# A change to a kernel

A Trainium2 kernel in raw Bass. Each change is traced through the code before it is run; then its result is given, and at the end why.

## The inputs

The reference program's inputs, by name, type and shape:

~~~text
L0_attn_hidden_states: float32 [1, 1024, 512]
L0_attn_Wq: float32 [4096, 512]
L0_attn_bq: float32 [4096]
L0_attn_Wk: float32 [1024, 512]
L0_attn_bk: float32 [1024]
L0_attn_Wv: float32 [1024, 512]
L0_attn_bv: float32 [1024]
L0_attn_Wo: float32 [512, 4096]
L0_attn_M: float32 [8, 128, 128]
L0_attn_z: float32 [8, 128]
L0_ffn_ln_w: float32 [512]
L0_ffn_gate_w: float32 [1792, 512]
L0_ffn_up_w: float32 [1792, 512]
L0_ffn_down_w: float32 [512, 1792]
L1_attn_Wqkv: float32 [512, 544]
L1_attn_Wo: float32 [512, 512]
L1_ffn_base_W: float32 [512, 512]
L1_ffn_gate_W: float32 [28, 512]
L1_ffn_lora_A: float32 [28, 8, 512]
L1_ffn_lora_B: float32 [28, 512, 8]
~~~

## The kernel

This version passes the check below. Parts that the changes do not touch are left out, as marked.

~~~python
from contextlib import ExitStack
import numpy as np
import concourse.bass as bass
from concourse import mybir
F32 = mybir.dt.float32
F32R = mybir.dt.float32r
BF16 = mybir.dt.bfloat16
U32 = mybir.dt.uint32
ALU = mybir.AluOpType
ACT = mybir.ActivationFunctionType
X = mybir.AxisListType.X
P = 128
S = 1024
HID = 512
NT = S // P
# ... lines 16 to 20 left out
INNER = 1792
NJ = INNER // P
RMS_EPS = 1e-5
HALF = 4
# ... lines 25 to 33 left out
STK = 64
# ... lines 35 to 123 left out
        for step, after, place in (("turn0", 0, 4), ("norm0", 1, 2), ("turn1", 1, 4), ("norm1", 2, 2), ("turn2", 2, 4),
                                   ("high", 3, 1), ("low", 3, 3), ("project0", 4, 0), ("project1", 4, 1),
                                   ("project2", 4, 2), ("project3", 4, 3), ("stats", 5, 1), ("apply", 6, 0)):
            slots[enter[t] + after][4][place].append((t, step))
        for step, after, place in (("stats3", -1, 1), ("norm3", 0, 0), ("turn3", 0, 4), ("high3", 1, 1), ("low3", 1, 3)):
# ... lines 129 to 131 left out
def build(nc, A, out):
    ctx = ExitStack()
    with ctx:
# ... lines 135 to 160 left out
        shift_t = sb("shift_t", [STK, 2, P], F32R)
# ... lines 162 to 207 left out
        silu = at("silu", c_at, 58, [P, 2, HALF * P])
        hid = at("hid", c_at, 62, [P, 2, HALF * P])
        hid_hi = at("hid_hi", c_at, 66, [P, 2, HALF * P], F32R)
        hid_lo = at("hid_lo", c_at, 70, [P, 2, HALF * P], F32R)
# ... lines 212 to 215 left out
        qs = at("qs", c_at, 106, [P, 2, H1, STK], F32R)
        qt = at("qt", c_at, 0, [P, PAIRS, S], F32R)
        kt = at("kt", c_at, 64, [P, 2, S], F32R)
        ks = at("ks", c_at, 72, [P, 2, 2, STK], F32R)
# ... lines 220 to 232 left out
        psum = ctx.enter_context(nc.psum_tensor("psum", [P, 8, BANK], F32))
        TR = [psum[:, b, :] for b in (6, 7, 6, 4)]
        Q0, SIGT, Y0 = psum[:, 0:2, :], psum[:, 2:4, :], [psum[:, 4, :], psum[:, 5, :]]
        GATE, UP, Y1 = psum[:, 0, :], psum[:, 1, :], psum[:, 2:6, :]
        QP, KVP, STKT = [psum[:, 0, :], psum[:, 1, :]], psum[:, 7, 0:2 * D1], [psum[:, 4, :], psum[:, 5, :]]
# ... lines 238 to 249 left out
        pre_var, pre_rstd, nx_ready, tr_done, nt_hi_ready, nt_ready = (
            sems(n, PHASES) for n in ("pre_var", "pre_rstd", "nx_ready", "tr_done", "nt_hi_ready", "nt_ready"))
        nx_unscaled = sem("nx_unscaled")
        y_done, post_var, post_rstd, delta_ready, x_ready = (
            sems(n, PHASES) for n in ("y_done", "post_var", "post_rstd", "delta_ready", "x_ready"))
# ... lines 255 to 262 left out
        wf_hi_ready, wf_ready, g_done, u_done, silu_ready, hid_f_ready, hid_hi_ready, hid_ready, down_done = map(
            sem, ("wf_hi_ready", "wf_ready", "g_done", "u_done", "silu_ready", "hid_f_ready", "hid_hi_ready",
                  "hid_ready", "down_done"))
# ... lines 266 to 268 left out
        qkv_done, q_hi_ready, k_hi_ready, v_ready, qs_ready, ks_ready, pads_ready, qs_bias = map(
            sem, ("qkv_done", "q_hi_ready", "k_hi_ready", "v_ready", "qs_ready", "ks_ready", "pads_ready", "qs_bias"))
        ktr_done, kt_ready, qtr_done, qt_act, qt_dve = map(sem, ("ktr_done", "kt_ready", "qtr_done", "qt_act", "qt_dve"))
# ... lines 272 to 292 left out
        def cols(t):
            return slice(t * P, (t + 1) * P)
        def tile_transpose(p, t):
            if p in (1, 2):
                return mt_hi[:, :, cols(t)], mt_lo[:, :, cols(t)]
            if p == 3:
                return qt[:, 0:KC, cols(t)], qt[:, KC:2 * KC, cols(t)]
            return nt_hi[:, t % 2], nt_lo[:, t % 2]
        def delta_of(p, t):
            if p == 1 and t % HALF >= 2:
                return nx[:, 1, t % 2, :]
            return (delta3 if p == 3 else delta)[:, t % 2, :]
        def f32(ap):
            return ap.bitcast(F32)
        block = ctx.enter_context(nc.Block())
        @block.sync
        def _(sp):
# ... lines 310 to 329 left out
            for c in range(2 * NJ):
# ... lines 331 to 335 left out
                sp.dma_start(wf_raw[:, c % RAW_BUFS, :], A["wf"][c % NJ]).then_inc(wf_in[c % RAW_BUFS], 16)
                if c == 4:
                    sp.wait_ge(y_done[0], NT)
                    sp.dma_start(wkv_raw[:], A["wkv"]).then_inc(wkv_in, 16)
                    sp.dma_start(qbias[:].rearrange("p t h b -> p t (h b)"), A["c_qbias"]).then_inc(tab_in, 16)
            for t in range(NT):
                sp.wait_ge(shift_t_ready, t + 1)
                for p in range(2):
                    for part in range(2):
                        row = STK * p + BIAS_ROWS - 2 + part
                        src = (2 * p + part) * PAIRS
                        sp.dma_start(f32(qt[row:row + 1, :, cols(t)]), f32(shift_t[src:src + PAIRS, t % 2, :]))\
                          .then_inc(shift_in[t % 2], 16)
                if t == 1:
                    sp.wait_ge(qs_bias, 2 * NT)
                    sp.wait_ge(ktr_done, NT)
# ... lines 352 to 364 left out
            for t in range(NT):
                sp.wait_ge(x_ready[3], t + 1)
                sp.dma_start(out[0, cols(t), :], x[:, t, :]).then_inc(out_sem, 16)
            sp.wait_ge(out_sem, 16 * NT)
        @block.vector
        def _(dve):
# ... lines 371 to 375 left out
            def stats(kind, i, src, ready):
                link(dve.bn_stats(bn[:, kind, i, :], src))
                link(dve.bn_aggr(mv[:, kind, i, :], bn[:, kind, i, :]))
                v = mv[:, kind, i, 1:2]
                if kind == 0 and i // NT == 1:
                    ins = dve.tensor_scalar(ve[:, kind, i:i + 1], v, 1.0 + RMS_EPS, LN_EPS * RMS_EPS, ALU.mult, ALU.add)
                else:
                    ins = dve.tensor_scalar(ve[:, kind, i:i + 1], v, LN_EPS, None, ALU.add)
                ins.then_inc(ready, 1)
            def pre_stats(p, t):
                if p == 0:
                    dve.wait_ge(x_in[t], 16)
                else:
                    dve.wait_ge(x_ready[p - 1], t + 1)
                stats(0, p * NT + t, x[:, t, :], pre_var[p])
            def pre_norm(p, t):
                i = p * NT + t
                dve.wait_ge(pre_rstd[p], t + 1)
                if t >= 2:
                    dve.wait_ge(tr_done[p], t - 1)
                dve.tensor_scalar(nx[:, int(p == 1), t % 2, :], x[:, t, :], mv[:, 0, i, 0:1], rstd[:, 0, i:i + 1],
                                  ALU.subtract, ALU.mult).then_inc(nx_unscaled if p == 1 else nx_ready[p], 1)
            def pre_lo(p, t):
                hi, lo = tile_transpose(p, t)
                dve.wait_ge(nt_hi_ready[p], t + 1)
# ... lines 401 to 407 stand in the diff
                dve.tensor_tensor(wq_lo[:, k, :], wq_raw[:, k, :], f32(wq_hi[:, k, :]), ALU.subtract)\
                   .then_inc(wq_ready, 1)
            def wo_sum(h):
                dve.wait_ge(wo0_in[h % WO_BUFS], 16 * (h // WO_BUFS + 1))
                if h >= 2:
                    dve.wait_ge(wsum_lo_ready, h - 1)
                dve.tensor_reduce(wsum[:, 0], wo0_raw[:, h % WO_BUFS].rearrange("p g n -> p n g"), X, ALU.add)\
                   .then_inc(wsum_ready[0], 1)
            def wo_low(h):
                dve.wait_ge(wsum_hi_ready, h + 1)
                if h >= 2:
                    dve.wait_ge(mw_done, h - 1)
                dve.tensor_tensor(wsum_lo[:, h % 2], wsum[:, h % 2], f32(wsum_hi[:, h % 2]), ALU.subtract)\
                   .then_inc(wsum_lo_ready, 1)
            def mw_low(h):
                dve.wait_ge(mw_hi_ready, h + 1)
                dve.tensor_tensor(mw_lo[:, h, :], Y0[h % 2], f32(mw_hi[:, h, :]), ALU.subtract).then_inc(mw_ready, 1)
            def q_bias(t):
                dve.wait_ge(q0_done, t + 1)
                if t == 0:
                    dve.wait_ge(bz_in, 32)
                if t:
                    dve.wait_ge(q0_exp, t)
                    dve.wait_ge(q0_relu, t)
# ... lines 432 to 442 left out
                dve.reciprocal(den[:, t, 2, :], den[:, t, 1, :]).then_inc(den_ready, 1)
            def sig_low(t):
                dve.wait_ge(sigt_hi_ready, t + 1)
                dve.tensor_tensor(sigt_lo[:], SIGT.rearrange("p a (h n) -> p (a h) n", h=H0 // 2), f32(sigt_hi[:]),
                                  ALU.subtract).then_inc(sigt_ready, 1)
            def hidden(c):
                dve.wait_ge(silu_ready, c + 1)
                dve.wait_ge(u_done, c + 1)
                if c >= 2:
                    dve.wait_ge(hid_ready, c - 1)
                dve.tensor_tensor(hid[:, c % 2, :], silu[:, c % 2, :], UP, ALU.mult).then_inc(hid_f_ready, 1)
            def hidden_low(c):
                dve.wait_ge(hid_hi_ready, c + 1)
                dve.tensor_tensor(hid_lo[:, c % 2, :], hid[:, c % 2, :], f32(hid_hi[:, c % 2, :]), ALU.subtract)\
                   .then_inc(hid_ready, 1)
            pre_stats(0, 0)
            pre_norm(0, 0)
            pre_stats(0, 1)
            wq_low(0)
            pre_lo(0, 0)
            pre_norm(0, 1)
            for k in range(1, KC):
                wq_low(k)
            pre_lo(0, 1)
# ... lines 467 to 480 stand in the diff
                        wo_sum(h)
                for h in range(first, min(first + 2, last)):
                    wo_low(h)
                if first + 2 < last and first % 2 == 0:
                    wo_sum(first + 2)
                if i == 0:
                    dve.wait_ge(mask_in, 16)
                    dve.tensor_copy(masks[:], mask_raw[:]).then_inc(mask_ready, 1)
                if i < NT:
                    q_bias(i)
                if i + 2 < NT:
                    pre_norm(0, i + 2)
                if i < NT:
                    sigma(i)
                for h in range(first, last):
                    mw_low(h)
                    if h + 2 < last:
                        wo_low(h + 2)
                if 2 <= i:
                    post_stats(0, i - 2, Y0[i % 2])
                if 3 <= i:
                    pre_lo(1, i - 3)
                if i + 2 < NT:
                    pre_lo(0, i + 2)
                if i < NT:
                    denominator(i)
            def y1(t):
                return Y1[:, t % HALF, :]
# ... lines 509 to 525 stand in the diff
                if 0 <= turned + 2 < HALF:
# ... lines 527 to 534 stand in the diff
                dve.scalar_tensor_tensor(s[:, :, QLO:QLO + D1], QP[t % 2].rearrange("p (h d) -> p h d", d=D1), SCALE,
                                         f32(s[:, :, QHI:QHI + D1]), ALU.mult, ALU.subtract).then_inc(qs_ready, 1)
            def k_low(t):
                dve.wait_ge(k_hi_ready, t + 1)
                for r in range(2):
                    ins = dve.tensor_tensor(ks[:, t % 2, r, QHI + D1:QLO], KVP[:, 0:D1],
                                            f32(ks[:, t % 2, r, QHI:QHI + D1]), ALU.subtract)
                    ins.then_inc(ks_ready, 1)
            def q_turned(t):
                for g in (1, 3):
                    dve.wait_ge(qtr_done, 4 * t + g + 1)
                    dve.tensor_copy(qt[:, 4 * g:4 * g + 4, cols(t)],
                                    STKT[g % 2].rearrange("p (j n) -> p j n", j=4)).then_inc(qt_dve, 1)
            def row_maxima(t, n):
                b = t % 2
                use = s1_base[t] + n
                if n < len(pieces[t]):
                    q, j, nh, k0, kw, part = pieces[t][n]
                    dve.wait_ge(s1_done, use + 1)
                    if n == 0 and t >= 2:
                        dve.wait_ge(shift_ready, t - 1)
                    dve.tensor_reduce(rowmax[:, b, part, q, j:j + nh],
                                      s1_bank(use)[:, 0:nh * kw].rearrange("p (h k) -> p h k", h=nh), X, ALU.max)\
                       .then_inc(s1_read, 1)
                    if n < len(pieces[t]) - 1:
                        return
                    dve.wait_ge(s1_read, use + 1)
                    m = rowmax[:, b, 0, :]
                    if (t + 1) * P > BANK:
                        link(dve.tensor_tensor(wshift[:, b, 0, :], rowmax[:, b, 0, :], rowmax[:, b, 1, :], ALU.max))
                        m = wshift[:, b, 0, :]
                    link(dve.tensor_tensor(wshift[:, b, 1, :], w0[:, t, :], m, ALU.subtract))
                    w = wshift[:, b, 1, :]
                    link(dve.tensor_copy(shift[:, b, :, 0, :].bitcast(F32R), w))
                    dve.tensor_tensor(shift[:, b, :, 1, :], w, shift[:, b, :, 0, :], ALU.subtract)\
                       .then_inc(shift_ready, 1)
                else:
                    dve.wait_ge(s1_done, use + 1)
                    if t >= 2:
                        dve.wait_ge(shift_in[b], 64 * (t // 2))
                    dve.tensor_copy(shift_t[:, b, :], s1_bank(use)[0:STK, 0:P]).then_inc(s1_read, 1)
# ... lines 576 to 592 stand in the diff
                if step in ("norm0", "norm1"):
                    q = int(step == "norm1")
                    dve.wait_ge(bg_o, 2 * t + q + 1)
                    o = BG.rearrange("p (i g v) -> p i g v", i=4, g=4)
                    r = rsum[:, t % 2, q, :].rearrange("p (i g) -> p i g", i=4)
                    link(dve.reciprocal(r, o[:, :, :, D1]))
                    to = attn.rearrange("p (g i q d) -> p i g q d", g=4, i=4, q=2)[:, :, :, q, :]
                    dve.tensor_tensor(to, o[:, :, :, 0:D1], r.unsqueeze(3).broadcast_to([P, 4, 4, D1]), ALU.mult)\
                       .then_inc(bg_o_read, 1)
                elif step == "low":
                    dve.wait_ge(at_hi_ready, t + 1)
                    dve.tensor_tensor(at_lo, BG.rearrange("p (k n) -> p k n", k=KC), f32(at_hi), ALU.subtract)\
                       .then_inc(bg_a_read, 1)
                elif step == "stats":
                    post_stats(2, t, BG)
                elif step == "stats3":
                    pre_stats(3, t)
                elif step == "norm3":
                    pre_norm(3, t)
                elif step == "low3":
                    pre_lo(3, t)
            def gates(t):
                dve.wait_ge(l3_done, t + 1)
                l = logit[:, t % 2, :]
                link(dve.tensor_copy(l, L3[t % 2][:, 0:NE]))
# ... lines 618 to 661 left out
        def _(act):
            def split_hi(dst, src, sem_, scale=1.0):
                act.activation(dst, src, ACT.Copy, scale=scale).then_inc(sem_, 1)
            def pre_hi(p, t):
                hi, _ = tile_transpose(p, t)
                act.wait_ge(tr_done[p], t + 1)
                if p == 0 and t >= 2:
                    act.wait_ge(q0_done, t - 1)
                split_hi(hi, TR[p].rearrange("p (k n) -> p k n", k=KC), nt_hi_ready[p])
            def post_apply(p, t, y):
                i = p * NT + t
                act.wait_ge(post_rstd[p], t + 1)
                if p == 1:
                    if t >= HALF:
                        act.wait_ge(x_ready[p], t - HALF + 1)
                elif t >= 2:
                    act.wait_ge(x_ready[p], t - 1)
                act.activation(delta_of(p, t), y, ACT.Identity, bias=mv[:, 1, i, 0:1],
                               scale=rstd[:, 1, i:i + 1]).then_inc(delta_ready[p], 1)
            act.wait_ge(wq_in[0], 16)
            split_hi(wq_hi[:, 0, :], wq_raw[:, 0, :], wq_hi_ready)
            pre_hi(0, 0)
# ... lines 684 to 686 left out
            pre_hi(0, 1)
            act.wait_ge(m_in, 16)
            split_hi(m_hi[:], m_raw[:], m_hi_ready)
            def sig_high(t):
                act.wait_ge(sigt_done, t + 1)
                if t:
                    act.wait_ge(y_done[0], t)
                split_hi(sigt_hi[:], SIGT.rearrange("p a (h n) -> p (a h) n", h=H0 // 2), sigt_hi_ready)
            def weight_hi(c):
                act.wait_ge(wf_in[c % RAW_BUFS], 16 * (c // RAW_BUFS + 1))
                if c >= WBUFS:
                    act.wait_ge(down_done, c - WBUFS + 1)
# ... lines 699 to 706 left out
            for i in range(NT + 2):
                if 2 <= i:
                    sig_high(i - 2)
                if 1 <= i <= NT:
                    act.wait_ge(den_ready, i)
                    for h in range(H0):
                        w = slice(h * D0, (h + 1) * D0)
                        s = sig[:, (i - 1) % 2, w]
                        ins = act.activation(s, s, ACT.Copy, scale=den[:, i - 1, 2, h:h + 1])
                    ins.then_inc(sig_scaled, 1)
                first, last = (HEADS_AT[i], HEADS_AT[i + 1]) if i < 3 else (0, 0)
                def wsum_high(h):
                    act.wait_ge(wsum_ready[h % 2], h // 2 + 1)
                    if h >= 2:
                        act.wait_ge(mw_done, h - 1)
                    split_hi(wsum_hi[:, h % 2], wsum[:, h % 2], wsum_hi_ready)
                for h in range(first, min(first + 2, last)):
                    wsum_high(h)
                if i < NT:
                    act.wait_ge(q0_ready, i + 1)
                    if i:
                        act.wait_ge(sig_ready, i)
                    act.activation(e0[:], q0[:], ACT.Exp).then_inc(q0_exp, 1)
                    act.activation(q0[:], q0[:], ACT.Relu).then_inc(q0_relu, 1)
                for h in range(first, last):
                    act.wait_ge(mw_done, h + 1)
                    split_hi(mw_hi[:, h, :], Y0[h % 2], mw_hi_ready)
                    if h + 2 < last:
# ... lines 735 to 741 stand in the diff
                if i + 2 < NT:
                    pre_hi(0, i + 2)
                if 2 <= i:
                    post_apply(0, i - 2, Y0[i % 2])
                if i == NT:
                    weight_hi(1)
# ... lines 748 to 755 stand in the diff
                    pre_hi(2, c - NJ - 4)
                act.wait_ge(hid_f_ready, c + 1)
# ... lines 758 to 763 stand in the diff
                if c == NJ:
                    for t in range(HALF):
                        post_apply(1, t, Y1[:, t, :])
# ... lines 767 to 782 stand in the diff
                    act.activation(vals[:, t, 0:D1], KVP[:, D1:2 * D1], ACT.Copy).then_inc(v_ready, 1)
                    act.activation(kk[:, :, QHI:QHI + D1], KVP[:, 0:D1].unsqueeze(1).broadcast_to([P, 2, D1]), ACT.Copy)\
                       .then_inc(act_step, 1)
# ... lines 786 to 791 stand in the diff
                                       STKT[g % 2].rearrange("p (j n) -> p j n", j=4), ACT.Copy).then_inc(qt_act, 1)
                if t < NT:
                    s = qs[:, t % 2, :, :]
                    if t >= 2:
                        act.wait_ge(qtr_done, 4 * (t - 1))
                    q = QP[t % 2].rearrange("p (h d) -> p h d", d=D1)
# ... lines 798 to 805 stand in the diff
                    if t:
                        act.wait_ge(bg_o, 2 * t)
                    act.activation(o_sb[:], PV, ACT.Copy).then_inc(o_read, 1)
                elif step == "high":
                    act.wait_ge(bg_a, t + 1)
                    if t:
                        act.wait_ge(y_done[2], t)
                    split_hi(at_hi, BG.rearrange("p (k n) -> p k n", k=KC), at_hi_ready)
                elif step == "apply":
                    post_apply(2, t, BG)
                elif step == "high3":
                    pre_hi(3, t)
            def experts(e):
                i = e // 2
                if e % 2 == 0:
                    if i < NT:
                        act.wait_ge(gap_ready, i + 1)
                        act.activation(prob[:, i, 1:2], prob[:, i, 0:1], ACT.Exp).then_inc(gap_exp, 1)
                else:
                    if 1 <= i <= NT:
                        t = i - 1
                        act.wait_ge(ht_done, t + 1)
                        if t >= 2:
                            act.wait_ge(y_done[3], t - 1)
                        split_hi(ht_hi[:, t % 2], HT[0:ER // 2, :].rearrange("p (c n) -> p c n", c=2), ht_hi_ready)
# ... lines 831 to 847 left out
        def _(pool):
# ... lines 849 to 871 left out
            def add(p, t):
                pool.wait_ge(delta_ready[p], t + 1)
# ... lines 874 to 876 left out
            pool.memset(vals[:, :, D1:D1 + 1], 1.0).then_inc(pads_ready, 1)
            pre_scale(0, 0)
            pre_scale(0, 1)
            def weight_lo(c):
                pool.wait_ge(wf_hi_ready, c + 1)
                b, r = c % WBUFS, c % RAW_BUFS
                pool.tensor_tensor(wf_lo[:, b, :], wf_raw[:, r, :], f32(wf_hi[:, b, :]), ALU.subtract)\
                    .then_inc(wf_ready, 1)
            def wo_sum(h):
                b = h % WO_BUFS
                pool.wait_ge(wo0_in[b], 16 * (h // WO_BUFS + 1))
                w = wo0_raw[:, b]
                pool.tensor_tensor(w[:, 0:2], w[:, 0:2], w[:, 2:4], ALU.add).then_inc(wo_half, 1)
                pool.wait_ge(wo_half, h // 2 + 1)
                if h >= 2:
                    pool.wait_ge(wsum_lo_ready, h - 1)
                pool.tensor_tensor(wsum[:, 1], w[:, 0], w[:, 1], ALU.add).then_inc(wsum_ready[1], 1)
            pool.wait_ge(m_hi_ready, 1)
            pool.tensor_tensor(m_lo[:], m_raw[:], f32(m_hi[:]), ALU.subtract).then_inc(m_ready, 1)
            for i in range(NT + 2):
                for h in range(HEADS_AT[min(i, 3)], HEADS_AT[min(i + 1, 3)]):
                    if h % 2:
                        wo_sum(h)
                if 3 <= i:
                    pre_scale(1, i - 3)
                if i + 2 < NT:
                    pre_scale(0, i + 2)
                if 3 <= i:
                    weigh(i - 3)
                if i < NT:
                    pool.wait_ge(sig_ready, i + 1)
# ... lines 908 to 920 stand in the diff
                    weigh(NT - 1)
                if c >= 2:
                    weight_lo(c)
                if c == NJ + 1:
                    for t in range(HALF):
                        post_scale(1, t)
                if 0 <= c - NJ - 2 < HALF:
                    add(1, c - NJ - 2)
                if 9 <= c < 9 + KC:
                    k = c - 9
                    pool.wait_ge(wkv_hi_ready, k + 1)
                    pool.tensor_tensor(wkv_lo[:, k], wkv_raw[:, k], f32(wkv_hi[:, k]), ALU.subtract)\
                        .then_inc(wkv_ready, 1)
                if c == 9 + KC:
                    pool.memset(f32(qs[:, :, :, QLO + D1:STK]), 0.0).then_inc(pads_ready, 1)
                if 0 <= c - NJ - 4 < HALF:
                    pre_scale(2, c - NJ - 4)
# ... lines 938 to 943 stand in the diff
                add(1, t)
            for t in range(NT):
                b = t % 2
                if t >= 2:
                    pool.wait_ge(qtr_done, 4 * (t - 1))
                    pool.wait_ge(ktr_done, t - 1)
                if t == 0:
                    pool.wait_ge(tab_in, 64)
                pool.tensor_copy(qs[:, b, :, 0:BIAS_ROWS], qbias[:, t]).then_inc(qs_bias, 1)
                pool.tensor_copy(ks[:, b, :, 0:BIAS_ROWS],
                                 kbias[:, t, :].unsqueeze(1).broadcast_to([P, 2, BIAS_ROWS])).then_inc(qs_bias, 1)
                if 1 <= t <= HALF:
                    pre_scale(2, t + HALF - 1)
            pool.wait_ge(wo1_in, 16)
            pool.wait_ge(qkv_done, NT)
            pool.tensor_copy(wo1_hi[:], wo1_raw[:]).then_inc(wo1_hi_ready, 1)
            pool.wait_ge(wo1_hi_ready, 1)
            pool.tensor_tensor(wo1_lo[:], wo1_raw[:], f32(wo1_hi[:]), ALU.subtract).then_inc(wo1_ready, 1)
            def expert_weights(k):
                pool.wait_ge(we_in[k % 2], 16 * (k // 2 + 1))
                pool.tensor_copy(we_hi[:, k, :], we_raw[:, k % 2, :]).then_inc(we_hi_ready, 1)
                pool.wait_ge(we_hi_ready, k + 1)
                pool.tensor_tensor(we_lo[:, k, :], we_raw[:, k % 2, :], f32(we_hi[:, k, :]), ALU.subtract)\
                    .then_inc(we_ready, 1)
# ... lines 968 to 989 left out
        def _(pe):
# ... lines 991 to 994 left out
            def turn(dst, src):
                return pe.transpose(dst, src, ident[:])
            def pre_turn(p, t):
                pe.wait_ge(nx_ready[p], t + 1)
                if t:
                    pe.wait_ge(nt_ready[p], t)
                for k in range(KC):
                    ins = turn(TR[p][:, k * P:(k + 1) * P], nx[:, int(p == 1), t % 2, k * P:(k + 1) * P])
                ins.then_inc(tr_done[p], 1)
            def gate_up(c, part):
                b = c % WBUFS
                tok = slice(c // NJ * HALF * P, (c // NJ + 1) * HALF * P)
                pe.wait_ge(wf_ready, c + 1)
                if c % NJ == 0:
                    pe.wait_ge(nt_ready[1], HALF * (c // NJ + 1))
                dst, start, free, done = ((GATE, GW, silu_ready, g_done), (UP, UW, hid_f_ready, u_done))[part]
                if c:
                    pe.wait_ge(free, c)
                else:
                    pe.wait_ge(q0_ready, NT)
                for k in range(KC):
                    w = slice(start + k * P, start + (k + 1) * P)
                    pe.matmul(dst, wf_hi[:, b, w], mt_hi[:, k, tok], start=(k == 0), stop=False)
                    pe.matmul(dst, wf_hi[:, b, w], mt_lo[:, k, tok], start=False, stop=False)
                    ins = pe.matmul(dst, wf_lo[:, b, w], mt_hi[:, k, tok], start=False, stop=(k == KC - 1))
                ins.then_inc(done, 1)
            pe.wait_ge(id_in, 16)
            pre_turn(0, 0)
            pre_turn(0, 1)
            for i in range(NT + 2):
                if i < NT:
                    pe.wait_ge(nt_ready[0], i + 1)
                    if i:
                        pe.wait_ge(q0_ready, i)
                    for n in range(2):
                        for k in range(KC):
                            if i == 0 and n == 0:
                                pe.wait_ge(wq_ready, k + 1)
                            w = slice(n * HID, (n + 1) * HID)
                            ins = product(Q0[:, n, :], nt_hi[:, i % 2, k], nt_lo[:, i % 2, k],
                                          wq_hi[:, k, w], wq_lo[:, k, w], k == 0, k == KC - 1)
                    ins.then_inc(q0_done, 1)
                if i < 3:
                    if i == 0:
                        pe.wait_ge(m_ready, 1)
                    for h in range(HEADS_AT[i], HEADS_AT[i + 1]):
                        pe.wait_ge(wsum_lo_ready, h + 1)
                        if h >= 2:
# ... lines 1043 to 1053 stand in the diff
                    if t == 0:
                        pe.wait_ge(mw_ready, H0)
                    if t >= 2:
                        pe.wait_ge(delta_ready[0], t - 1)
                    for h in range(H0):
                        ins = product(Y0[t % 2], sigt_hi[:, h], sigt_lo[:, h], mw_hi[:, h], mw_lo[:, h],
                                      h == 0, h == H0 - 1)
                    ins.then_inc(y_done[0], 1)
                if 3 <= i:
                    pre_turn(1, i - 3)
                if i + 2 < NT:
                    pre_turn(0, i + 2)
                if 1 <= i <= NT:
                    t = i - 1
                    pe.wait_ge(sig_scaled, t + 1)
                    if t:
                        pe.wait_ge(sigt_ready, t)
# ... lines 1071 to 1078 stand in the diff
                w = slice(DW, DW + HID)
                for m in range(HALF):
                    if c == NJ:
# ... lines 1082 to 1102 stand in the diff
                dst = s1_bank(use)
                if use >= s1_base[2] + S1_BUFS:
                    pe.wait_ge(s1_read, use - S1_BUFS + 1)
                elif use >= s1_base[2]:
                    pe.wait_ge(s1_read, s1_base[2])
                elif use >= 2:
                    pe.wait_ge(s1_read, use - 1)
                if n == len(pieces[t]):
                    pe.wait_ge(shift_ready, t + 1)
                    pe.transpose(dst[0:STK, 0:P], shift[:, t % 2].rearrange("p q s j -> p (q s j)"), ident[:])\
                      .then_inc(s1_done, 1)
                    return
                q, j, nh, k0, kw, part = pieces[t][n]
                diagonal = k0 + kw == (t + 1) * P
                for i in range(nh):
                    ins = pe.matmul(dst[:, i * kw:(i + 1) * kw], qt[:, j + i, cols(t)], kt[:, q, k0:k0 + kw],
                                    start=(i == 0), stop=not diagonal, skip_group_check=True)
                if diagonal:
                    ins = pe.matmul(dst[:, 0:nh * kw].rearrange("p (h k) -> p h k", h=nh)[:, :, kw - P:kw],
                                    masks[:, 0, :], masks[:, 1, :].unsqueeze(1).broadcast_to([P, nh, P]),
                                    start=False, stop=True, skip_group_check=True)
                ins.then_inc(s1_done, 1)
# ... lines 1125 to 1154 stand in the diff
                            pe.wait_ge(qt_act, 2 * u + 1)
                        if g == 3:
                            pe.wait_ge(qt_dve, 2 * u + 1)
                        for j in range(4):
                            pair = 4 * g + j
# ... lines 1160 to 1167 stand in the diff
                    last = early[t][-1][0]
                    pe.wait_ge(qt_act, 2 * (last + 1))
                    pe.wait_ge(qt_dve, 2 * (last + 1))
                for item in early[t]:
                    s1_item(*item)
            def s2_piece(use, t, kb, p, g):
                dst = s2_bank(use)
                if use < last_use + 2:
                    if use >= S2_BUFS:
                        pe.wait_ge(p_ready, use - S2_BUFS + 1)
                elif use < last_use + 4:
                    pe.wait_ge(s1_read, s1_base[NT - 1] + len(pieces[NT - 1]) + 1)
                else:
                    pe.wait_ge(p_ready, use - 4 + 1)
                diagonal = kb == t
                ins = pe.matmul(dst, kt[:, p, cols(kb)], qt[:, 4 * g:4 * g + 4, cols(t)],
                                start=True, stop=not diagonal, skip_group_check=True)
                if diagonal:
                    ins = pe.matmul(dst, masks[:, 0, :], masks[:, 2, :].unsqueeze(1).broadcast_to([P, 4, P]),
                                    start=False, stop=True, skip_group_check=True)
                ins.then_inc(s2_done, 1)
            def values(batch, t, kb, p):
                pe.wait_ge(p_ready, 4 * batch + 4)
                if kb == 0 and p == 0 and t:
                    pe.wait_ge(o_read, t)
# ... lines 1193 to 1197 left out
            def back(t, step):
                if step in ("turn0", "turn1"):
                    q = int(step == "turn1")
                    if q == 0:
                        pe.wait_ge(o_read, t + 1)
                        if t:
                            pe.wait_ge(delta_ready[2], t)
                        if turned3_before[t]:
                            pe.wait_ge(nt_ready[3], turned3_before[t])
                    else:
                        pe.wait_ge(bg_o_read, 2 * t + 1)
                    for i in range(4):
                        ins = turn(BG[:, i * P:(i + 1) * P], o_sb[:, q, i * P:(i + 1) * P])
                    ins.then_inc(bg_o, 1)
                elif step == "turn2":
                    pe.wait_ge(bg_o_read, 2 * t + 2)
                    for k in range(KC):
                        ins = turn(BG[:, k * P:(k + 1) * P], attn[:, k * P:(k + 1) * P])
                    ins.then_inc(bg_a, 1)
                elif step[:-1] == "project":
# ... lines 1218 to 1223 left out
                    if k == KC - 1:
                        ins.then_inc(y_done[2], 1)
                elif step == "turn3":
                    pe.wait_ge(delta_ready[2], projected_before[t])
                    pre_turn(3, t)
            def experts(e):
                i = e // 2
                if e % 2 == 0 and i < NT:
                    pe.wait_ge(nt_ready[3], i + 1)
# ... lines 1233 to 1241 left out
                    if i >= 4:
                        pe.wait_ge(delta_ready[3], i - 3)
                    for k in range(KC):
                        product(O3[i % 4], hi[:, k], lo[:, k], we_hi[:, k, 0:HID], we_lo[:, k, 0:HID], k == 0, False)
                if e % 2 and 2 <= i < NT + 2:
# ... lines 1247 to 1253 left out
                    ins.then_inc(y_done[3], 1)
                if e % 2 and 1 <= i <= NT:
# ... lines 1256 to 1259 left out
                    for c in range(2):
                        ins = turn(HT[0:ER // 2, c * P:(c + 1) * P], hs[:, t % 2, c * (ER // 2):(c + 1) * (ER // 2)])
                    ins.then_inc(ht_done, 1)
            pe.wait_ge(qt_act, 2 * NT)
# ... lines 1264 to 1284 left out
def layouts(i):
# ... lines 1286 to 1288 left out
    gate, up = (i[f"L0_ffn_{n}_w"].reshape(NJ, P, KC, P).transpose(0, 3, 2, 1).reshape(NJ, P, KC * P)
                for n in ("gate", "up"))
    down = i["L0_ffn_down_w"].T.reshape(NJ, P, HID)
# ... lines 1292 to 1319 left out
~~~

## The check

Each version is built for the chip and then run in the instruction-level simulator with its race detector on. The run must end, and the outputs must be finite and agree with the reference within bounds. A version can fail by a data race, a semaphore race, a deadlock, NaN or inf, wrong values, a read of memory that it has not written, or a refusal by the build. The simulator fills memory that was never written with NaN and refuses most reads of bytes that still belong to an earlier tile. The race detector takes semaphore waits and drains, with what follows from them, as order. Queue order serves between TensorE's matmuls and transposes, except in the row-tile case below; on another engine it does not order a compute instruction's write after an earlier compute instruction's read, whatever the distance. It also counts as data races, when nothing orders them, two engines on one PSUM bank and 32-partition quadrant, reads included; two matmuls from different row tiles of one tiling mode into one bank and quadrant; and two Pool instructions in which different Q7 cores both read or both write the same 16 partitions, the cores being counted from each operand's start partition. A wait on an engine's compute instruction covers its earlier compute instructions. Most reads of SBUF or PSUM bytes last written under another tensor's name are refused, padding included.

## Change 1, to the kernel above

~~~diff
--- before.py
+++ after.py
@@ -401,7 +401,7 @@
                 dve.tensor_tensor(lo, TR[p].rearrange("p (k n) -> p k n", k=KC), f32(hi), ALU.subtract)\
                    .then_inc(nt_ready[p], 1)
             def post_stats(p, t, y):
-                dve.wait_ge(y_done[p], t + 1 if p != 1 else t // HALF + 1)
+                dve.wait_ge(y_done[p], t + 1)
                 stats(1, p * NT + t, y, post_var[p])
             def wq_low(k):
                 dve.wait_ge(wq_hi_ready, k + 1)
@@ -467,14 +467,14 @@
             for i in range(NT + 2):
                 if 2 <= i:
                     sig_low(i - 2)
+                if i == NT + 1:
+                    hidden(0)
                 if 3 <= i:
                     pre_stats(1, i - 3)
                 if i + 2 < NT:
                     pre_stats(0, i + 2)
                 if 3 <= i:
                     pre_norm(1, i - 3)
-                if i == NT:
-                    hidden(0)
                 first, last = (HEADS_AT[i], HEADS_AT[i + 1]) if i < 3 else (0, 0)
                 for h in range(first, min(first + 2, last)):
                     if h % 2 == 0:
@@ -509,17 +509,17 @@
             hidden_low(0)
             for c in range(1, 2 * NJ):
                 turned = c - NJ - 4
+                hidden(c)
                 if c == 1:
                     pre_stats(1, NT - 1)
-                    pre_norm(1, NT - 1)
-                hidden(c)
-                if c == 1:
-                    pre_lo(1, NT - 1)
                 if 0 <= turned + 1 < HALF:
                     pre_norm(2, turned + 1)
                 if 0 <= turned < HALF:
                     pre_lo(2, turned)
                 hidden_low(c)
+                if c == 1:
+                    pre_norm(1, NT - 1)
+                    pre_lo(1, NT - 1)
                 if c == NJ:
                     for t in range(HALF):
                         post_stats(1, t, y1(t))
@@ -527,8 +527,6 @@
                     pre_stats(2, turned + 2)
             for t in range(HALF, NT):
                 post_stats(1, t, y1(t))
-            for p in range(2):
-                dve.memset(f32(kt[STK * (1 - p):STK * (2 - p), p, :]), 0.0).then_inc(pads_ready, 1)
             def q_low(t):
                 dve.wait_ge(q_hi_ready, t + 1)
                 s = qs[:, t % 2, :, :]
@@ -576,17 +574,18 @@
                     dve.wait_ge(s1_read, use + 1)
                     dve.sem_inc(shift_t_ready, 1)
             for t in range(NT + 1):
+                if 1 <= t <= HALF:
+                    pre_stats(2, t + HALF - 1)
+                if 2 <= t <= HALF + 1:
+                    pre_lo(2, t + HALF - 2)
                 if t < NT:
                     k_low(t)
                 if t >= 1:
                     q_turned(t - 1)
                 if 1 <= t <= HALF:
-                    pre_stats(2, t + HALF - 1)
+                    pre_norm(2, t + HALF - 1)
                 if t < NT:
                     q_low(t)
-                if 1 <= t <= HALF:
-                    pre_norm(2, t + HALF - 1)
-                    pre_lo(2, t + HALF - 1)
                 for item in early[t]:
                     row_maxima(*item)
             def back(t, step):
@@ -735,7 +734,7 @@
                         wsum_high(h + 2)
                 if i == NT - 1:
                     weight_hi(0)
-                if i == NT:
+                if i == NT + 1:
                     gate_silu(0)
                 if 3 <= i:
                     pre_hi(1, i - 3)
@@ -748,8 +747,6 @@
             for c in range(2 * NJ):
                 if c:
                     gate_silu(c)
-                if c == 1:
-                    pre_hi(1, NT - 1)
                 if c + 2 < 2 * NJ:
                     weight_hi(c + 2)
                 if 0 <= c - NJ - 4 < HALF:
@@ -758,6 +755,8 @@
                 if c >= 2:
                     act.wait_ge(down_done, c - 1)
                 split_hi(hid_hi[:, c % 2, :], hid[:, c % 2, :], hid_hi_ready)
+                if c == 1:
+                    pre_hi(1, NT - 1)
                 if 8 <= c < 8 + KC:
                     act.wait_ge(wkv_in, 16)
                     split_hi(wkv_hi[:, c - 8], wkv_raw[:, c - 8], wkv_hi_ready)
@@ -767,16 +766,12 @@
             for t in range(HALF, NT):
                 post_apply(1, t, Y1[:, t - HALF, :])
             for t in range(NT + 1):
-                if t >= 1:
-                    u = t - 1
-                    act.wait_ge(ktr_done, u + 1)
-                    for p in range(2):
-                        r = slice(STK * p, STK * (p + 1))
-                        act.activation(kt[r, p, cols(u)], STKT[0][r, 0:P], ACT.Copy).then_inc(kt_ready, 1)
+                if 2 <= t <= HALF + 1:
+                    pre_hi(2, t + HALF - 2)
                 if t < NT:
                     act.wait_ge(qkv_done, t + 1)
                     if t == 0:
-                        act.wait_ge(pads_ready, 5)
+                        act.wait_ge(pads_ready, 4)
                     if t >= 2:
                         act.wait_ge(ktr_done, t - 1)
                     kk = ks[:, t % 2, :, :]
@@ -786,6 +781,11 @@
                     act.activation(kk[:, :, QLO:QLO + D1], KVP[:, 0:D1].unsqueeze(1).broadcast_to([P, 2, D1]), ACT.Copy)\
                        .then_inc(k_hi_ready, 1)
                 if t >= 1:
+                    u = t - 1
+                    act.wait_ge(ktr_done, u + 1)
+                    for p in range(2):
+                        r = slice(STK * p, STK * (p + 1))
+                        act.activation(kt[r, p, cols(u)], TR[2][r, 0:P], ACT.Copy).then_inc(kt_ready, 1)
                     for g in (0, 2):
                         act.wait_ge(qtr_done, 4 * u + g + 1)
                         act.activation(qt[:, 4 * g:4 * g + 4, cols(u)],
@@ -798,8 +798,6 @@
                     act.activation(s[:, :, QHI:QHI + 2 * D1].rearrange("p h (r d) -> p h r d", r=2),
                                    q.unsqueeze(2).broadcast_to([P, H1, 2, D1]), ACT.Copy, scale=SCALE)\
                        .then_inc(q_hi_ready, 1)
-                if 1 <= t <= HALF:
-                    pre_hi(2, t + HALF - 1)
             def back(t, step):
                 if step == "copy":
                     act.wait_ge(pv_done, batch_base[t] + 2 * (t + 1))
@@ -908,13 +906,11 @@
                     if i:
                         pool.wait_ge(den_ready, i)
                     pool.tensor_tensor(prod[:], sig[:, i % 2, :], z_b[:], ALU.mult).then_inc(prod_ready, 1)
-                if i == NT - 1:
-                    weight_lo(0)
                 if 2 <= i:
                     post_scale(0, i - 2)
                     add(0, i - 2)
-                if i == NT:
-                    weight_lo(1)
+                if NT - 1 <= i <= NT:
+                    weight_lo(i - NT + 1)
             for c in range(2 * NJ):
                 if c == 1:
                     pre_scale(1, NT - 1)
@@ -938,6 +934,7 @@
             pool.wait_ge(hid_ready, 2 * NJ)
             pool.wait_ge(down_done, 2 * NJ)
             pool.memset(f32(ks[:, :, :, QLO + D1:STK]), 0.0).then_inc(pads_ready, 1)
+            pool.memset(f32(kt[:]), 0.0).then_inc(pads_ready, 1)
             for t in range(HALF, NT):
                 post_scale(1, t)
             for t in range(HALF, NT):
@@ -1043,11 +1040,6 @@
                             pe.wait_ge(mw_ready, h - 1)
                         product(Y0[h % 2], m_hi[:, h], m_lo[:, h], wsum_hi[:, h % 2], wsum_lo[:, h % 2], True, True)\
                             .then_inc(mw_done, 1)
-                if i == NT:
-                    gate_up(0, 0)
-                    gate_up(0, 1)
-                if i == NT + 1:
-                    gate_up(1, 0)
                 if 2 <= i:
                     t = i - 2
                     pe.wait_ge(sigt_ready, t + 1)
@@ -1071,8 +1063,9 @@
                     for h in range(H0):
                         ins = turn(SIGT[:, h // 4, (h % 4) * P:(h % 4 + 1) * P], sig[:, t % 2, h * D0:(h + 1) * D0])
                     ins.then_inc(sigt_done, 1)
-                if i == NT + 1:
-                    gate_up(1, 1)
+                if NT <= i:
+                    gate_up(i - NT, 0)
+                    gate_up(i - NT, 1)
             def down(c):
                 b, j = c % WBUFS, c % NJ
                 pe.wait_ge(hid_ready, c + 1)
@@ -1082,21 +1075,25 @@
                         pe.wait_ge(delta_ready[1], m + 1)
                     ins = product(Y1[:, m, :], hid_hi[:, c % 2, m * P:(m + 1) * P], hid_lo[:, c % 2, m * P:(m + 1) * P],
                                   wf_hi[:, b, w], wf_lo[:, b, w], j == 0, j == NJ - 1)
-                ins.then_inc(down_done, 1)
-                if j == NJ - 1:
-                    pe.wait_ge(down_done, c + 1)
-                    pe.sem_inc(y_done[1], 1)
+                    if j == NJ - 1:
+                        ins.then_inc(y_done[1], 1)
+                if j < NJ - 1:
+                    ins.then_inc(down_done, 1)
+                else:
+                    pe.wait_ge(y_done[1], HALF * (c // NJ + 1))
+                    pe.sem_inc(down_done, 1)
             for c in range(2 * NJ):
                 if c >= 2:
                     gate_up(c, 0)
                     gate_up(c, 1)
+                if 0 <= c - NJ - 4 < HALF:
+                    pre_turn(2, c - NJ - 4)
                 if c == 1:
                     pe.wait_ge(delta_ready[0], NT)
-                    pre_turn(1, NT - 1)
-                if 0 <= c - NJ - 4 < HALF:
-                    pre_turn(2, c - NJ - 4)
                 if c:
                     down(c - 1)
+                if c == 1:
+                    pre_turn(1, NT - 1)
             down(2 * NJ - 1)
             def s1_item(t, n):
                 use = s1_base[t] + n
@@ -1125,30 +1122,35 @@
             pe.wait_ge(wkv_ready, KC)
             for t in range(NT + 1):
                 u = t - 1
-                if u >= 0:
-                    if u == 0:
-                        pe.wait_ge(delta_ready[1], NT)
-                    else:
-                        pe.wait_ge(qt_act, 2 * u)
-                    pe.wait_ge(qs_bias, 2 * t)
-                    pe.wait_ge(ks_ready, 2 * t)
-                    turn(STKT[0][:, 0:P], f32(ks[:, u % 2].rearrange("p r c -> p (r c)"))).then_inc(ktr_done, 1)
+                if 2 <= t <= HALF + 1:
+                    if u:
+                        pe.wait_ge(kt_ready, 2 * u)
+                    pre_turn(2, t + HALF - 2)
                 if t < NT:
                     pe.wait_ge(nt_ready[2], t + 1)
                     if t >= 2:
                         pe.wait_ge(qs_ready, t - 1)
                     if t:
                         pe.wait_ge(v_ready, t)
+                        pe.wait_ge(ks_ready, 2 * t)
                     for dst, w in ((QP[t % 2], slice(0, HID)), (KVP, slice(HID, HID + 2 * D1))):
                         for k in range(KC):
                             ins = product(dst, mt_hi[:, k, cols(t)], mt_lo[:, k, cols(t)], wkv_hi[:, k, w], wkv_lo[:, k, w],
                                           k == 0, k == KC - 1)
                     ins.then_inc(qkv_done, 1)
                 if u >= 0:
+                    pe.wait_ge(nt_ready[2], min(NT, max(HALF, u + HALF)))
+                    if u:
+                        pe.wait_ge(kt_ready, 2 * u)
+                    pe.wait_ge(qs_bias, 2 * t)
+                    pe.wait_ge(ks_ready, 2 * t)
+                    turn(TR[2][:, 0:P], f32(ks[:, u % 2].rearrange("p r c -> p (r c)"))).then_inc(ktr_done, 1)
                     pe.wait_ge(qs_ready, t)
                     for g in range(4):
-                        if g == 0:
-                            pe.wait_ge(kt_ready, 2 * (u + 1))
+                        if g == 0 and u == 0:
+                            pe.wait_ge(delta_ready[1], NT)
+                        if g == 0 and u:
+                            pe.wait_ge(qt_act, 2 * u)
                         if g == 1 and u:
                             pe.wait_ge(qt_dve, 2 * u)
                         if g == 2:
@@ -1160,8 +1162,6 @@
                             ins = turn(STKT[g % 2][:, j * P:(j + 1) * P],
                                        f32(qs[:, u % 2, 2 * pair:2 * pair + 2, :].rearrange("p q c -> p (q c)")))
                         ins.then_inc(qtr_done, 1)
-                if 1 <= t <= HALF:
-                    pre_turn(2, t + HALF - 1)
                 if early[t]:
                     pe.wait_ge(mask_ready, 1)
                     pe.wait_ge(delta_ready[1], NT)
~~~

### Trace

1. Hunks in diff order.
 - `post_stats`: DVE wait on `y_done[1]` becomes `t + 1`.
 - DVE prologue: `hidden(0)` goes from i=8 to i=9, after `sig_low(7)`.
 - DVE FFN loop, c=1: `hidden(1)` first; `pre_norm(1,7)` and `pre_lo(1,7)` follow `hidden_low(1)`.
 - DVE: two `kt` memsets with two `pads_ready` increments leave.
 - DVE QKV loop: `pre_stats` and `pre_lo(2, t+2)` go first; `pre_norm(2, t+3)` goes before `q_low`.
 - ACT: `gate_silu(0)` to i=9; `pre_hi(1,7)` after the c=1 split; `pre_hi(2, t+2)` leads the QKV trip; the `kt` copy comes later and reads `TR[2]` (bank 6) instead of `STKT[0]` (bank 4); `pads_ready` wait 5 becomes 4.
 - Pool: `weight_lo(0)`/`(1)` after the adds; new `memset(f32(kt[:]))`.
 - PE: `gate_up(0,*)`, `gate_up(1,*)` at the ends of i=8, 9; `down` increments `y_done[1]` per tile and `down_done` by `sem_inc` when j=13; `pre_turn(1,7)` after `down(0)`; QKV trip reordered, key transpose to bank 6.

2. Count of `y_done[1]`. `if j == NJ - 1: ins.then_inc(y_done[1], 1)` stands inside `for m`, so c=13 gives 1..4 and c=27 gives 5..8. DVE waits t+1 = 1..8, matching. After c=13 tile 0's statistics may read bank 2 while PE writes bank 3: different banks. The next writes to bank 2 are c=14, under `pe.wait_ge(delta_ready[1], m + 1)`, which follows ACT's read, which follows the statistics. `down_done` at c=13: `wait_ge(y_done[1], 4)`, then `sem_inc`; at c=27, wait 8. All increments come from PE, the last matmul being complete first, so every count is still one per c. Does the new count upset a printed reader? Apart from PE's own wait in `down`, only `post_stats` is printed as one.

3. Prologue at i=8. PE runs y0(6), `pre_turn(1,5)`, the transposes of sig 7, then `gate_up(0,*)`: `wf_ready` 1 (Pool i=7, after ACT's `weight_hi(0)` at i=7), `nt_ready[1]` 4 (DVE `pre_lo(1,3)` at i=6), `q0_ready` 8. Pool i=8: `add(0,6)` needs ACT's `post_apply(0,6)`, then `weight_lo(1)` needs `weight_hi(1)`, next on ACT. No loop.

4. Prologue at i=9. ACT: `sig_high(7)` (`y_done[0]` 7 from i=8), `gate_silu(0)`, `pre_hi(1,6)`, `post_apply(0,7)`. DVE: `sig_low(7)`, `hidden(0)` (`silu_ready` 1, `u_done` 1 from PE i=8), `pre_stats(1,6)`, `pre_norm(1,6)`, `post_stats(0,7)`, `pre_lo(1,6)`. PE: y0(7) on `sigt_ready` 8, `pre_turn(1,6)`, `gate_up(1,0)` on `silu_ready` 1, `gate_up(1,1)` on `hid_f_ready` 1. Could `hidden(0)` ahead of `pre_norm(1,6)` block PE? It needs ACT's `gate_silu(0)`, which precedes `pre_hi(1,6)` and so does not wait for it, and `u_done` 1 from PE i=8. Pool's `weigh(6)` precedes `post_scale(0,7)`, so the chain drains. Banks 0 and 1 are rewritten only after `silu_ready` and `hid_f_ready`.

5. c=1. PE: `delta_ready[0]` 8, `down(0)` on `hid_ready` 1, `pre_turn(1,7)`. DVE: `hidden_low(0)`, `hidden(1)`, `pre_stats(1,7)`, `hidden_low(1)`, `pre_norm(1,7)`, `pre_lo(1,7)`. ACT: `gate_silu(1)`, `weight_hi(3)`, split 1, `pre_hi(1,7)`. Does `weight_hi(3)` close a cycle? It waits `down_done` 4 − WBUFS when 3 >= WBUFS. WBUFS is left out; with 2 the earlier code would already have needed `down(1)`, which needs split 1, so it is at least 3 and `down(0)` suffices. `down(0)` is now before `pre_turn(1,7)`, so it does not wait for the norm. Pool's c=1 `pre_scale(1,7)` needs `pre_stats(1,7)`, issued before `hidden_low(1)`; `weigh(7)` needs the norm; then `weight_lo(2)` frees `gate_up(2)`. Tile 7 is needed in mt only at c=14 (`nt_ready[1]` 8). `down(0)` writes banks 2–5: SIGT was read by `sig_low(7)` (`sigt_ready` 8 waited) and Y0 by `post_apply(0,7)` (`delta_ready` 8).

6. New Pool memset. kt is at 64 with 8 KiB, so it lies over hid (62–66), hid_hi (66–70) and part of hid_lo (70–74). Pool waits `hid_ready` 28 and `down_done` 28. The last DVE reader of hid is `hidden_low(27)` itself; ACT's read is before it through `hid_hi_ready`; PE's reads of hid_hi and hid_lo precede `down_done` 28. All old accesses are ordered. The operand starts at partition 0 over 128 partitions, so each core keeps its native 16, the mapping the Trainium skill gives for GPSIMD. SBUF is legal for Pool.

7. `pads_ready`: vals, qs pad, ks pad, kt = 4, all from Pool; `act.wait_ge(pads_ready, 4)` matches. It precedes every ACT write to `kt`, so the write-after-write is ordered, and the zero halves reach PE through ACT's later increments. No deadlock: `post_apply(1,4..7)` on ACT needs Pool's `post_scale`, which comes after the memset, whose waits need only the finished FFN.

8. QKV trip t=1 (u=0). PE: qkv(1) on `nt_ready[2]` 2, `v_ready` 1, `ks_ready` 2. KVP bank 7 is read by ACT (v, k) and DVE `k_low`; `ks_ready` 2 is `k_low(0)`, two increments per tile, and follows ACT's last k copy. Key transpose: `nt_ready[2]` 4, so bank 6's last hi/lo reads are over; `qs_bias` 2, `ks_ready` 2. Group 0 waits `delta_ready[1]` 8 for bank 4, which also covers bank 5. ACT: k copies of tile 1, then `ktr_done` 1 and the kt copies, then qt groups. PE's `qs_ready` 1 is from DVE t=0. DVE: `pre_stats(2,4)` on `x_ready[1]` 5 (Pool `add(1,4)`), `k_low(1)`, `q_turned(0)`, `pre_norm(2,4)` with Pool's `pre_scale(2,4)` at t=1, `q_low(1)`. It drains.

9. t=2 (u=1). PE: `kt_ready` 2, `pre_turn(2,4)` on `nx_ready[2]` 5 (DVE t=1) and `nt_ready[2]` 4. ACT begins with `pre_hi(2,4)`, DVE does `pre_lo(2,4)`. qkv(2): `ks_ready` 4, `qs_ready` 1, `nt_ready[2]` 3. Key transpose: min(8, max(4, 5)) = 5, so `pre_lo(2,4)` has left bank 6; `kt_ready` 2 covers the former copy. Group 0: `qt_act` 2 frees bank 4. Pool t=2 waits `qtr_done` 4 and `ktr_done` 1, both t=1.

10. Middle and last. t=5: `pre_turn(2,7)` needs `nx_ready[2]` 8 (DVE t=4) and `kt_ready` 8 (u=0..3); the key transpose waits 8. t=4 qkv needs `nt_ready[2]` 5, done at t=2; t=7 needs 8, done at t=5. t=8: no qkv, transpose u=7 on `kt_ready` 14, `ks_ready` 16. `pre_norm(2,6)` at t=3 waits `tr_done[2]` 5, from PE t=2.

11. Removed `kt_ready` 2(u+1) wait: does a score matmul read kt unordered? Early items wait `qt_act` 2(last+1), and ACT does both kt copies of a tile before its qt copies, so that wait covers them. After the loop `pe.wait_ge(qt_act, 2 * NT)` covers tile 7 and also ACT's last read of bank 6. The bank map of `s1_bank` is left out. The early items rotate over two (`s1_read, use - 1`); banks 0, 1, 4–7 are taken by QP, STKT, TR and KVP, leaving 2 and 3, whose Y1 reads `delta_ready[1]` 8 covers.

12. ks reuse: ACT at t>=2 waits `ktr_done` t−1 before rewriting slot t%2, and `k_low` follows `k_hi_ready`. ACT reads `TR[2][64:128]` into kt partitions 64–127: fp32 PSUM read, SBUF write, legal.

13. No fault found. The riskiest access is bank 6, shared by tile and key transposes; `kt_ready` 2u one way and the `nt_ready[2]` wait the other close it. What is left is the unseen `s1_bank` map. The forecast is a pass.

Verdict before the run: it passes the check (chance of passing: 88 in 100).

### Result

The version passed the check.

## Why change 1 passed

A near version failed with a data race:

~~~text
PsumBankConflict: PSUM bank conflict (core 0): PE WRITE(psum) and the earlier Activation READ(psum) both use PSUM bank 7, partitions 0-31, and nothing orders them: the earlier instruction is Activation instruction #236 and engine PE is only synchronized with Activation instructions through #234.
Prior Instruction I-2765 : ACT Activation out=[dt.float32r@ks_90_set+38:[[256, 128], [64, 2], [1, 16]]] in=[dt.float32@psum_set+3584:[[4096, 128], [0, 2], [1, 16]], 0, 1, 0] func=ActivationFunctionType.Copy  update:S[k_hi_ready]++1
[cut]
~~~

From that version to this one:

~~~diff
--- before.py
+++ after.py
@@ -1133,4 +1133,5 @@
                     if t:
                         pe.wait_ge(v_ready, t)
+                        pe.wait_ge(ks_ready, 2 * t)
                     for dst, w in ((QP[t % 2], slice(0, HID)), (KVP, slice(HID, HID + 2 * D1))):
                         for k in range(KC):
~~~

The place that the near version broke is PSUM bank 7 in the QKV loop. `KVP` is `psum[:, 7, 0:2 * D1]`. PE's products for tile t rewrite it while three readers of tile t-1 may still be at work: ACT's copy into `vals`, ACT's two copies into `kk`, and DVE's `k_low`.

The change moves the key transpose, with its `pe.wait_ge(ks_ready, 2 * t)`, from ahead of the QKV products to behind them. At t=1 the only wait on tile 0's readers that would remain ahead of the products is `pe.wait_ge(v_ready, t)`, which covers only the `vals` copy; from t=2 on, the previous trip's `pe.wait_ge(qt_act, 2 * u + 1)` and `pe.wait_ge(qt_dve, 2 * u + 1)` already follow the key copies and `k_low` of tile t-1. The added `pe.wait_ge(ks_ready, 2 * t)` before the products closes the gap: `k_low(t-1)` brings `ks_ready` to 2t, and it waits `k_hi_ready`, the increment of ACT's last key copy, so ACT's and DVE's reads are all behind it.

The near version lacks only that line. Its message pairs a PE write in bank 7 with an ACT read, `I-2765`, that updates `k_hi_ready`, instruction #236, with PE synchronized through #234. Two ACT instructions beyond the `vals` copy fits the two key copies, so #234 is likely the one with `v_ready`. The rule comes from the check and the message, and the PSUM page also calls for guarding by bank and quadrant. DVE's unordered read there is not named; not run.

On a chip. No chip run of this version is shown, and a pass in the simulator leaves that open.

The trace in hindsight. Step 8 decided it: it names bank 7, its ACT and DVE readers, and `ks_ready` 2 as following ACT's last k copy. Step 9 repeats the wait with 4.

Step 13 ranks bank 6 as the riskiest access; the near version's run shows bank 7 broke when its one line was missing. That is a misplaced emphasis, since step 8 had closed bank 7.

Steps 5 and 11 rested on left-out lines: WBUFS was inferred from the earlier code, and banks 2 and 3 for `s1_bank` came by elimination. The pass shows no fault on the run taken but does not print either value.

To carry over. When a block that carries a wait is moved behind a PSUM write, list every reader of that bank on every engine, and check that the waits left ahead of the write cover the last of them, not just the first copy.
